# A change to a kernel

A Trainium2 kernel in raw Bass. Each change is traced through the code before it is run; then its result is given, and at the end why.

## The inputs

From the reference program:

~~~python
kernel_name = 'mk_adj_preln_d2_adj_r2_6a01e2'
_drawn_inputs = setup_inputs
def setup_inputs(seed: int=0):
    np.random.seed(seed)
    _w = jnp.asarray
    def _rec_inputs():
        import jax
        import jax.numpy as jnp
        _gk = jax.random.key(seed)
        x = -0.0005207 + 1.001 * jax.random.normal(jax.random.fold_in(_gk, 1), (8192, 128), jnp.float32)
        _a = jax.random.bernoulli(jax.random.fold_in(_gk, 2), 0.000488281, (8192, 8192))
        _a = jnp.logical_or(_a, jnp.swapaxes(_a, -1, -2))
        _a = jnp.logical_or(_a, jnp.eye(8192, dtype=bool))
        adj = _a.astype(jnp.int32)
        return (x, adj)
    x, adj = _rec_inputs()
    def _L0_gnn_setup():
        import jax, jax.numpy as jnp
        import numpy as np
        ALPHA = 0.2
        NEG_INF = -9000000000000000.0
        key = jax.random.key(seed)
        k1, k2, k3, k4 = jax.random.split(key, 4)
        N, F_in, F_out = (4096, 128, 128)
        x = jax.random.normal(k1, (N, F_in), dtype=jnp.float32)
        adj = jax.random.randint(k2, (N, N), 0, 2, dtype=jnp.int32)
        W = jax.random.normal(k3, (F_in, F_out), dtype=jnp.float32) * (1.0 / np.sqrt(F_in))
        a = jax.random.normal(k4, (2 * F_out, 1), dtype=jnp.float32) * 0.05
        return {'x': x, 'adj': adj, 'W': W, 'a': a}
    _L0_gnn_all = _L0_gnn_setup()
    _L0_gnn_in = {k: v for k, v in _L0_gnn_all.items() if k in ('W', 'a')}
    del _L0_gnn_all
    def _L1_gnn_setup():
        import math
        import jax, jax.numpy as jnp
        import numpy as np
        N = 4096
        F_IN = 128
        F_OUT = 128
        key = jax.random.key(seed)
        ks = jax.random.split(key, 9)
        s = 1.0 / math.sqrt(F_IN)
        return {'x': jax.random.normal(ks[0], (N, F_IN), dtype=jnp.float32), 'adj': jax.random.randint(ks[1], (N, N), 0, 2, dtype=jnp.int32), 'Wq': jax.random.uniform(ks[2], (F_OUT, F_IN), jnp.float32, -s, s), 'bq': jax.random.uniform(ks[3], (F_OUT,), jnp.float32, -s, s), 'Wk': jax.random.uniform(ks[4], (F_OUT, F_IN), jnp.float32, -s, s), 'bk': jax.random.uniform(ks[5], (F_OUT,), jnp.float32, -s, s), 'Wv': jax.random.uniform(ks[6], (F_OUT, F_IN), jnp.float32, -s, s), 'bv': jax.random.uniform(ks[7], (F_OUT,), jnp.float32, -s, s)}
    _L1_gnn_all = _L1_gnn_setup()
    _L1_gnn_in = {k: v for k, v in _L1_gnn_all.items() if k in ('Wq', 'bq', 'Wk', 'bk', 'Wv', 'bv')}
    del _L1_gnn_all
    return {'x': x, 'adj': adj, 'L0_gnn_W': _L0_gnn_in['W'], 'L0_gnn_a': _L0_gnn_in['a'], 'L1_gnn_Wq': _L1_gnn_in['Wq'], 'L1_gnn_bq': _L1_gnn_in['bq'], 'L1_gnn_Wk': _L1_gnn_in['Wk'], 'L1_gnn_bk': _L1_gnn_in['bk'], 'L1_gnn_Wv': _L1_gnn_in['Wv'], 'L1_gnn_bv': _L1_gnn_in['bv']}
def setup_inputs(seed=0):
    import zlib
    import numpy as np
    out = dict(_drawn_inputs(seed))
    spreads = {}
    factors = {'L1_gnn_Wq': 4.857, 'L1_gnn_bq': 8.0, 'L1_gnn_Wk': 4.468, 'L1_gnn_bk': 8.0}
    for name, (base, spread) in spreads.items():
        noise = np.random.default_rng([zlib.crc32(name.encode()), seed]).standard_normal(out[name].shape)
        drawn = base * np.exp(spread * noise) if base else spread * noise
        out[name] = jnp.asarray(drawn.astype(out[name].dtype))
    for name, factor in factors.items():
        out[name] = (out[name] * factor).astype(out[name].dtype)
    return out
~~~

## The kernel

This version passes the check below. Parts that the changes do not touch are left out, as marked.

~~~python
from contextlib import ExitStack
import concourse.bass as bass
from concourse import mybir
P = 128
F32 = mybir.dt.float32
F16 = mybir.dt.float16
BF16 = mybir.dt.bfloat16
I32 = mybir.dt.int32
U32 = mybir.dt.uint32
U16 = mybir.dt.uint16
ALU = mybir.AluOpType
ACT = mybir.ActivationFunctionType
# ... lines 13 to 20 left out
DEPTH = 3
ROUND = 1.5 * 2 ** 29
SLOTS = 24
REGULAR = 6
OVER = SLOTS - REGULAR
OWN = 1 + REGULAR
CHUNKS = 3
ROWS = OWN + CHUNKS
QCOLS = CHUNKS * 128
GROUP = 4
QUARTERS = 4
# ... lines 32 to 37 stand in the diff
    T = N // P
    G = T // GROUP
    SCALE = float(D) ** -0.5
    DE = D + 1
    QUARTER = N // QUARTERS
    x_tiles = x.rearrange("(t p) d -> p t d", p=P)
    out_tiles = out.rearrange("(t p) d -> p t d", p=P)
    col = lambda v: v.rearrange("(p o) -> p o", o=1)
    table0 = nc.dram_tensor("table0", [N + 1, WIDTH], F32, kind="Internal").ap()
    table1 = nc.dram_tensor("table1", [N + 1, D], F32, kind="Internal").ap()
    with ExitStack() as ctx:
        ARENA = 53000
        arena = ctx.enter_context(nc.sbuf_tensor("arena", [P, ARENA], F32))
# ... lines 51 to 53 left out
        def place(shape, dt=F32):
            count = 1
            for n in shape:
                count *= n
            words = -(-count * (2 if dt in (BF16, F16, U16) else 4) // 4)
# ... lines 59 to 64 left out
            v = v[:, 0:count]
# ... lines 66 to 70 left out
        X = place([T, D])
# ... lines 72 to 95 left out
        slot_all = place([T, CHUNKS])
        pad_all = place([T, 1 + SLOTS], BF16)
        iota_q = place([CHUNKS])
        iota_over = place([OVER])
        iota_odd = place([QCOLS], F16)
        mine = place([GROUP, QCOLS])
        dist = place([2, QCOLS], F16)
        hot = place([GROUP, CHUNKS, OVER])
        owned_list = place([GROUP, CHUNKS, DEALT])
# ... lines 105 to 108 left out
        weighted = place([CHUNKS, P])
# ... lines 110 to 113 left out
        slot_e = place([2, CHUNKS, OVER])
        S = place([2, 1 + SLOTS])
        neg_max = place([2, 1])
        gap = place([2, CHUNKS])
# ... lines 118 to 145 left out
        upto = place([P], BF16)
# ... lines 147 to 160 left out
        over16 = place([2], BF16)
        dealt = place([GROUP, DEALT])
        e10 = place([ROWS])
        picked = place([CHUNKS, OVER])
        ww = place([D + 2])
        stage = place([GROUP, D])
# ... lines 167 to 202 left out
        wrsum = place([1])
        wrrec = place([1])
        wAT = place([P])
        wz = place([D])
        wzneg = place([D])
        wzexp = place([D])
        wzpos = place([D])
        bank = lambda n: psum[:, n, :]
        V = [bank(0), bank(1)]
        deal_ps = [bank(2 + k)[:, 0:CHUNKS * DEALT].rearrange("p (c k) -> p c k", c=CHUNKS) for k in range(2)]
# ... lines 213 to 219 stand in the diff
        own_ps = [bank(k)[:, 0:CHUNKS * P].rearrange("p (c q) -> p c q", c=CHUNKS) for k in range(2)]
        uq_ps = [bank(2 + k)[:, 0:CHUNKS * DE].rearrange("p (c d) -> p c d", c=CHUNKS) for k in range(2)]
        h_col_ps = bank(7)[:, 0:P]
        u_ps = bank(7)[:, 128:128 + DE]
        accT_ps = [bank(4 + k)[:, 256:256 + P] for k in range(2)]
        o_ps = [bank(4 + k)[:, 384:384 + D] for k in range(2)]
        consts_in = sem("consts_in")
        x_in = [sem(f"x_in{k}") for k in range(4)]
        diag_in = sem("diag_in")
        pool_consts = sem("pool_consts")
# ... lines 230 to 251 left out
        top_done = sem("top_done")
        decoded = sem("decoded")
# ... lines 254 to 256 left out
        count_done = sem("count_done")
        count_kept = sem("count_kept")
        ends_done = sem("ends_done")
        split_done = sem("split_done")
        in_step = sem("in_step")
        mine_done = sem("mine_done")
        deal_done = sem("deal_done")
# ... lines 264 to 266 left out
        owned_done = sem("owned_done")
# ... lines 268 to 296 left out
        shift_done = sem("shift_done")
        stage_done = sem("stage_done")
        table1_in = sem("table1_in")
# ... lines 300 to 344 left out
        w_o_done = sem("w_o_done")
        w_z_done = sem("w_z_done")
        w_zneg_done = sem("w_zneg_done")
        w_zpos_done = sem("w_zpos_done")
        w_zexp_done = sem("w_zexp_done")
        w_y_done = sem("w_y_done")
        w_x_done = sem("w_x_done")
        WCH = 512
        WCHUNKS = N // WCH
        PER_QUARTER = max(QUARTER // WCH, 1)
        WTILES = WCH // P
# ... lines 356 to 363 stand in the diff
            return not isinstance(t, int) or 0 <= t - lag < T
        def at_least(eng, what, n):
            if not isinstance(n, int) or n > 0:
                eng.wait_ge(what, n)
        def unrolled(body, end):
            for g in range(end):
                body(g)
        def bodies(eng, body, lo, hi, end):
            for g in range(lo):
                body(g)
            with eng.Fori(lo, hi) as g:
# ... lines 375 to 381 left out
        def groups(eng, body):
            body(0, True, G == 1)
            with eng.Fori(1, G - 1) as g:
                body(g, False, False)
            body(G - 1, False, True)
        one = lambda v: v.rearrange("p (o k) -> p o k", o=1)
        @block.sync
        def _(sp):
            for k in range(4):
                sp.dma_start(X[:, 16 * k:16 * k + 16, :], x_tiles[:, 16 * k:16 * k + 16, :]).then_inc(x_in[k], 16)
            def load_adj(tile, k, q):
                sp.dma_start(adj_sb[:, k, q, :], adj[bass.ds(tile * P, P), q * QUARTER:(q + 1) * QUARTER])\
                  .then_inc(adj_in[k][q], 16)
            for n, w in enumerate((W, Wq, Wk, Wv)):
                sp.dma_start(weights[:, n, :], w).then_inc(consts_in, 16)
            for n, v in enumerate((a[0:D, :], a[D:2 * D, :], col(bq), col(bk))):
                sp.dma_start(cols[:, n:n + 1], v).then_inc(consts_in, 16)
            sp.dma_start(bvrow[0:1, :], bv.rearrange("(o d) -> o d", o=1)).then_inc(consts_in, 16)
            for n in range(2):
                for q in range(QUARTERS):
                    load_adj(n, n, q)
            def load_group(g):
                for b in range(GROUP):
                    s = g * GROUP + b
                    if live(s, -2):
# ... lines 407 to 413 stand in the diff
            bodies(sp, load_group, 4, 15, 19)
            sp.wait_ge(flag_done, 1)
            whole = sp.value_load(flag[0:1, 0:1], min_val=0, max_val=1)
            with sp.If(whole > 0):
                sp.wait_ge(x_done, T)
                sp.wait_ge(stage_done, T)
                sp.wait_ge(table1_in, 16 * G)
                sp.dma_start(X[:, :, :], x_tiles).then_inc(w_x_again, 16)
                for layer in range(2):
                    def load_whole(t, first):
                        for q in range(QUARTERS):
# ... lines 425 to 428 left out
                            sp.dma_start(wadj[:, q, :], adj[bass.ds(t * P, P), q * QUARTER:(q + 1) * QUARTER])\
# ... lines 430 to 432 left out
                sp.dma_start(out_tiles, X[:, :, :]).then_inc(out_written, 16)
                sp.wait_ge(out_written, 16)
            with sp.Else():
                sp.wait_ge(table1_in, 16 * G)
                def write_out(g):
                    sp.wait_ge(x_done, T + (g + 1) * GROUP)
                    sp.dma_start(out_tiles[:, bass.ds(g * GROUP, GROUP), :], X[:, bass.ds(g * GROUP, GROUP), :])\
                      .then_inc(out_written, 16)
                def own_rows(g):
                    for b in range(GROUP):
                        t = g * GROUP + b
                        sp.wait_ge(summed, T + t - 3)
                        sp.dma_start(Gt[:, b, 0, 0:D], table1[bass.ds(t * P + 1, P), :]).then_inc(self_in[b], 16)
                    if not isinstance(g, int) or g >= 2:
                        write_out(g - 2)
                bodies(sp, own_rows, 2, G, G)
                write_out(G - 2)
                write_out(G - 1)
                sp.wait_ge(out_written, 16 * G)
        @block.gpsimd
        def _(pool):
            small = dict(channel_multiplier=0, allow_small_or_imprecise_dtypes=True)
            scratch_u, scratch_p, scratch_q = hT[:, 0, 0:P], h_rows.rearrange("p a b d -> p (a b d)"), mine[:, 0, :]
# ... lines 456 to 472 left out
            nc.gpsimd.iota(iota_q[:, :], pattern=[[P, CHUNKS]], base=0, channel_multiplier=1,
# ... lines 474 to 484 left out
            for v in range(T):
# ... lines 486 to 488 left out
                for c in range(ROWS - 1):
                    pool.indirect_dma_start(Gt[:, v % GROUP, c + 1, :], None, table0,
                                            bass.IndirectOffsetOnAxis(idx_all[:, v, c:c + 1], 0))\
# ... lines 492 to 494 left out
            with pool.If(whole > 0):
                for layer in range(2):
                    with pool.Fori(0, WCHUNKS) as i:
                        pool.wait_ge(w_h_done, (i + 1) * WTILES + layer * T)
                        nc.gpsimd.tensor_copy(wH[:, bass.ds(i * WTILES, WTILES), :], wstage[:, :, :]).then_inc(w_h_kept, 1)
                    pool.wait_ge(w_ht_done, (layer + 1) * WCHUNKS)
                    def copy_rows(i, first):
                        if layer or not first:
                            pool.wait_ge(w_u_done, i + layer * T)
                        nc.gpsimd.tensor_copy(wrows[:, :], wHT[:, bass.ds(i * P, P)]).then_inc(w_rows_done, 1)
                    counted(pool, T, copy_rows)
            with pool.Else():
# ... lines 507 to 509 left out
                pool.wait_ge(table1_in, 16 * G)
                for t in range(T):
                    pool.wait_ge(summed, T + t - 3)
                    for c in range(ROWS - 1):
                        pool.indirect_dma_start(Gt[:, t % GROUP, c + 1, 0:D], None, table1,
                                                bass.IndirectOffsetOnAxis(idx_all[:, t, c:c + 1], 0))\
                            .then_inc(rows_in[t % GROUP], 16)
        @block.vector
        def _(dve):
# ... lines 519 to 525 left out
            nc.vector.tensor_copy(upto[:, :], hT[:, 0, 0:P]).then_inc(dve_consts, 1)
            nc.vector.tensor_scalar(iota_odd[:, :], mine[:, 0, :], 2.0, 1.0, ALU.mult, ALU.add).then_inc(dve_consts, 1)
# ... lines 528 to 531 left out
            for k in range(GROUP):
                nc.vector.tensor_copy(dealt[:, k, 0:P], ident[:, :]).then_inc(dve_consts, 1)
# ... lines 534 to 541 left out
            def hide_diag(tile, k):
                nc.vector.tensor_scalar(off_diag[:, k, :], ident16[:, :], neg_diag[:, bass.ds(tile, 1)], None, ALU.mult)\
# ... lines 544 to 561 left out
            for k in range(4):
                dve.wait_ge(x_in[k], 16)
                for n in range(16 * k, 16 * k + 16):
                    nc.vector.bn_stats(stats0[:, n, :], X[:, n, :]).then_inc(stats0_done, 1)
# ... lines 566 to 590 left out
            def keep_rows(i):
# ... lines 592 to 594 left out
                at_least(dve, table0_in[i % 4], 16 * (i // 4))
# ... lines 596 to 603 left out
            def decode(pair, k, tile):
                step = [0]
                def done(ins):
                    ins.then_inc(decoded, 1)
                    step[0] += 1
                def after(n):
                    dve.wait_ge(decoded, DECODE * pair + n)
                flat = words[:, k, :, :].rearrange("p n w -> p (n w)")
                high = lambda v: v.bitcast(U16).rearrange("p (n w h) -> p n w h", n=2, h=2)[:, :, :, 1]
                dve.wait_ge(top_done, tile + 2)
                done(nc.vector.tensor_scalar(moved[:, :], flat, ROUND, None, ALU.add))
                after(1)
                done(nc.vector.tensor_scalar(rounded[:, :], moved[:, :], -ROUND, None, ALU.add))
                after(2)
                done(nc.vector.tensor_single_scalar(tops[:, 0, :].bitcast(I32), rounded.bitcast(I32), 0x7F800000,
                                                    ALU.bitwise_and))
                done(nc.vector.tensor_tensor(node_base[:, :], flat, rounded[:, :], ALU.subtract))
                after(3)
                done(nc.vector.tensor_tensor(bits[:, 0, :], rounded[:, :], tops[:, 0, :], ALU.subtract))
                after(4)
                done(nc.vector.tensor_tensor(node_base.rearrange("p (n w) -> p n w", n=2), node_base.rearrange("p (n w) -> p n w", n=2),
                                             one(part_c).to_broadcast([P, 2, WORDS]), ALU.add))
                after(5)
                done(nc.vector.tensor_single_scalar(tops[:, 1, :].bitcast(I32), bits[:, 0, :].bitcast(I32), 0x7F800000,
                                                    ALU.bitwise_and))
                after(6)
                done(nc.vector.scalar_tensor_tensor(out=cand[:, :, 0:WORDS], in0=high(tops[:, 0, :]), scalar=4.0,
                                                    in1=node_base.rearrange("p (n w) -> p n w", n=2), op0=ALU.mult, op1=ALU.add))
                after(7)
                done(nc.vector.tensor_tensor(bits[:, 1, :], bits[:, 0, :], tops[:, 1, :], ALU.subtract))
                after(9)
                done(nc.vector.tensor_single_scalar(tops[:, 2, :].bitcast(I32), bits[:, 1, :].bitcast(I32), 0x7F800000,
                                                    ALU.bitwise_and))
                after(10)
                done(nc.vector.scalar_tensor_tensor(
                    out=second.rearrange("p n a w -> p n (a w)"),
                    in0=tops[:, 1:DEPTH, :].rearrange("p n w -> p (n w)").bitcast(U16)
                    .rearrange("p (n w h) -> p n w h", n=DEPTH - 1, h=2)[:, :, :, 1], scalar=4.0,
                    in1=one(node_base).to_broadcast([P, DEPTH - 1, 2 * WORDS]), op0=ALU.mult, op1=ALU.add))
                assert step[0] == DECODE, step
            def list_tile(tile, pair):
                k, to = tile % 2, dealt[:, tile % GROUP, LISTED:LISTED + SLOTS]
                dve.wait_ge(decoded, DECODE * (pair + 1))
                nc.vector.max(cand[:, k, WORDS:WORDS + 8], second[:, :, k, :]).then_inc(second_done, 1)
                dve.wait_ge(second_done, tile + 1)
                now = cand[:, k, :]
                for n in range(SLOTS // 8):
                    nc.vector.max(to[:, 8 * n:8 * n + 8], now).then_inc(list_top, 1)
                    if n + 1 < SLOTS // 8:
                        dve.wait_ge(list_top, SLOTS // 8 * tile + n + 1)
                        nc.vector.match_replace(cand2[:, n, :], to[:, 8 * n:8 * n + 8], now, -200000.0).then_inc(list_rest, 1)
                        dve.wait_ge(list_rest, (SLOTS // 8 - 1) * tile + n + 1)
                        now = cand2[:, n, :]
            def count(tile, r, pair):
                at = bass.ds(tile, 2)
                dve.wait_ge(list_top, SLOTS // 8 * (tile + 2))
                nc.vector.tensor_scalar(is_listed[:, :, :], dealt[:, r:r + 2, LISTED:LISTED + SLOTS], 0.0, None, ALU.is_gt)\
                  .then_inc(count_done, 1)
                dve.wait_ge(count_done, 4 * pair + 1)
                nc.vector.tensor_reduce(count_all[:, at], is_listed[:, :, :], AX.X, ALU.add).then_inc(count_done, 1)
                dve.wait_ge(count_done, 4 * pair + 2)
                nc.vector.tensor_scalar(over16[:, :], count_all[:, at], -float(REGULAR), 0.0, ALU.add, ALU.max)\
                  .then_inc(count_done, 1)
                nc.vector.tensor_scalar(len_all[:, at], count_all[:, at], -float(REGULAR), 0.0, ALU.add, ALU.max)\
                  .then_inc(count_done, 1)
                nc.vector.tensor_copy(dealt[:, r:r + 2, P:DEALT:DEALT - 1 - P], self_s1[:, at, :]).then_inc(count_kept, 1)
            def split(tile, r, pair):
                at = bass.ds(tile, 2)
                dve.wait_ge(ends_done, pair + 1)
                nc.vector.tensor_tensor(dealt[:, r:r + 2, LISTED + SLOTS], ends_ps, over16[:, :], ALU.subtract).then_inc(split_done, 1)
                nc.vector.scalar_tensor_tensor(out=mid_all[:, at], in0=ends_ps, scalar=-2.0, in1=over16[:, :],
                                               op0=ALU.mult, op1=ALU.add).then_inc(split_done, 1)
                nc.vector.tensor_scalar(end_all[:, at], ends_ps, 1.0, None, ALU.mult).then_inc(split_done, 1)
            def mark(v, b):
                dve.wait_ge(dist_done, v + 1)
                nc.vector.tensor_scalar(mine[:, b, :], dist[:, b % 2, :], len_all[:, v:v + 1], None, ALU.is_lt)\
                  .then_inc(mine_done, 1)
            PICK_STEPS = 5
            def pick(v, b):
                ps = owned_list[:, b, :, :]
                at = bass.ds(v, 1)
                cut = lambda w: w.rearrange("p o (c k) -> p (o c) k", k=1)
                def after(n):
                    dve.wait_ge(pick_done, PICK_STEPS * v + n)
                over = LISTED + REGULAR
                dve.wait_ge(owned_done, v + 1)
                nc.vector.tensor_tensor(slot_all[:, at, :], one(iota_q), one(ps[:, :, LISTED + SLOTS]), ALU.subtract)\
                  .then_inc(pick_done, 1)
                nc.vector.tensor_scalar(pad_all[:, at, :], one(dealt[:, b, P:LISTED + SLOTS]), 0.0, NEG, ALU.is_le, ALU.mult)\
                  .then_inc(pick_done, 1)
                after(1)
                nc.vector.tensor_tensor(hot[:, b, :, :], one(iota_over).to_broadcast([P, CHUNKS, OVER]),
                                        cut(slot_all[:, at, :]).to_broadcast([P, CHUNKS, OVER]), ALU.is_equal)\
                  .then_inc(pick_done, 1)
                after(3)
                nc.vector.tensor_tensor(picked[:, :, :], hot[:, b, :, :], ps[:, :, over:LISTED + SLOTS], ALU.mult)\
                  .then_inc(pick_done, 1)
                after(4)
                nc.vector.tensor_reduce(dealt[:, b, over:over + CHUNKS], picked[:, :, :], AX.X, ALU.add).then_inc(pick_done, 1)
                after(5)
                nc.vector.tensor_scalar(idx_all[:, v, :], dealt[:, b, LISTED:over + CHUNKS], 0.0, float(N), ALU.max, ALU.min)\
                  .then_inc(idx_done, 1)
# ... lines 706 to 721 left out
            def maxima(tt, k):
# ... lines 723 to 726 left out
                nc.vector.tensor_reduce(neg_max[:, k, :], S[:, k, :], AX.X, ALU.max, negate=True).then_inc(max_done, 1)
# ... lines 728 to 730 left out
            def weigh(tt, k, r):
                dve.wait_ge(p_done, 2 * tt + 2)
                dve.wait_ge(owned_done, tt + 1)
# ... lines 734 to 752 left out
            def finish(w, tt, k):
                at = bass.ds(w, 1)
                at_least(dve, x_done, tt - 1)
# ... lines 756 to 759 left out
                nc.vector.scalar_tensor_tensor(out=X[:, at, :], in0=y[:, k:k + 1, :], scalar=-1.0, in1=X[:, at, :],
                                               op0=ALU.add, op1=ALU.add).then_inc(x_done, 1)
            def measure(w, b):
                dve.wait_ge(x_done, w + 1)
                nc.vector.bn_stats(stats[:, b, :], X[:, bass.ds(w, 1), :]).then_inc(stats_done, 1)
# ... lines 765 to 777 left out
            def polish(g):
# ... lines 779 to 783 left out
                nc.vector.scalar_tensor_tensor(out=m_sq[:, :], in0=m_var[:, :], scalar=EPS, in1=m_sq[:, :],
                                               op0=ALU.add, op1=ALU.mult).then_inc(moment1, 1)
                after(7)
                nc.vector.tensor_scalar(m_sq[:, :], m_sq[:, :], -0.5, 1.5, ALU.mult, ALU.add).then_inc(moment1, 1)
                after(8)
                at_least(dve, stage_done, g * GROUP)
                nc.vector.tensor_tensor(m_rstd[:, :], m_root[:, :], m_sq[:, :], ALU.mult).then_inc(moment1, 1)
                after(9)
                nc.vector.scalar_tensor_tensor(out=m_shift[:, :], in0=m_sum[:, :], scalar=-0.5, in1=m_rstd[:, :],
                                               op0=ALU.mult, op1=ALU.mult).then_inc(shift_done, 1)
            def survey(g):
# ... lines 795 to 802 stand in the diff
                    if live(t, LATE):
# ... lines 804 to 811 stand in the diff
                        elif n < OWN and live(t, DONE):
# ... lines 813 to 818 stand in the diff
                        total(w, w % 2, D + 3)
                    if t < 3:
                        for i in range(12 * t, min(12 * t + 12, UNITS)):
                            keep_turned(i)
                            if i:
# ... lines 824 to 831 stand in the diff
                            decode(pair, pair % 2, t - 1)
# ... lines 833 to 847 stand in the diff
                        dve.wait_ge(bad_summed, 1)
                        nc.vector.tensor_scalar(flag[0:1, :], bad_ps, 0.5, None, ALU.is_gt).then_inc(flag_done, 1)
            def judge():
                dve.wait_ge(mask_done, QUARTERS * T)
                dve.wait_ge(split_done, 3 * PAIRS)
                nc.vector.tensor_reduce(sums[:, :], sum_all[:, :, :], AX.X, ALU.add).then_inc(bad_done, 1)
                nc.vector.tensor_tensor(counts[:, :], count_all[:, :], self_s1[:, :, 0], ALU.add).then_inc(bad_done, 1)
                nc.vector.tensor_scalar(is_over[:, :], end_all[:, :], float(QCOLS), None, ALU.is_gt).then_inc(bad_done, 1)
                dve.wait_ge(bad_done, 2)
                nc.vector.tensor_tensor(sums[:, :], sums[:, :], counts[:, :], ALU.not_equal).then_inc(bad_done, 1)
                nc.vector.tensor_scalar(is_bare[:, :], counts[:, :], 1.0, None, ALU.is_lt).then_inc(bad_done, 1)
                dve.wait_ge(bad_done, 5)
                nc.vector.tensor_reduce(bad[:, 0:1], sums[:, :], AX.X, ALU.max).then_inc(bad_done, 1)
                nc.vector.tensor_reduce(bad[:, 1:2], is_over[:, :], AX.X, ALU.max).then_inc(bad_done, 1)
                nc.vector.tensor_reduce(bad[:, 2:3], is_bare[:, :], AX.X, ALU.max).then_inc(bad_done, 1)
                dve.wait_ge(bad_done, 8)
                nc.vector.tensor_reduce(bad_row[:, :], bad[:, :], AX.X, ALU.max).then_inc(bad_done, 1)
# ... lines 865 to 867 left out
            with dve.If(whole > 0):
                def moments(nth):
                    with dve.Fori(0, T) as i:
                        dve.sem_inc(in_step, 1)
                        nc.vector.bn_stats(stats_w[:, bass.ds(i, 1), :], X[:, bass.ds(i, 1), :]).then_inc(w_stats_done, 1)
# ... lines 873 to 889 left out
                for layer in range(2):
# ... lines 891 to 896 left out
                    with dve.Fori(0, WCHUNKS) as i:
                        dve.wait_ge(w_h_turned, i + 1 + layer * WCHUNKS)
                        nc.vector.tensor_copy(wHT[:, bass.ds(i * WCH, WCH)], wpsT[0]).then_inc(w_ht_done, 1)
                    with dve.Fori(0, T) as i:
# ... lines 901 to 923 left out
                        nc.vector.tensor_reduce(wnmax[:, :], wpmax[:, :], AX.X, ALU.max).then_inc(w_pmax_done, 1)
# ... lines 925 to 941 left out
                        nc.vector.tensor_tensor(X[:, bass.ds(i, 1), :], X[:, bass.ds(i, 1), :],
                                                wzpos.rearrange("p (o d) -> p o d", o=1), ALU.add).then_inc(w_x_done, 1)
            with dve.Else():
                def prepare(t, b):
                    at = bass.ds(t, 1)
                    nc.vector.tensor_tensor(hot[:, b, :, :], one(iota_over).to_broadcast([P, CHUNKS, OVER]),
                                            slot_all[:, at, :].rearrange("p o (c k) -> p (o c) k", k=1)
                                            .to_broadcast([P, CHUNKS, OVER]), ALU.is_equal).then_inc(hot_done, 1)
                    dve.wait_ge(dist_done, T + t + 1)
                    nc.vector.tensor_scalar(mine[:, b, :], dist[:, b % 2, :], len_all[:, at], None, ALU.is_lt)\
                      .then_inc(mine_done, 1)
# ... lines 953 to 956 left out
                def score1(u, b, k, n):
                    dve.wait_ge(rows_in[b], 16 * (ROWS - 1) * n)
                    dve.wait_ge(self_in[b], 16 * (n - G))
                    dve.wait_ge(own_done, u + 1)
                    for c in range(CHUNKS):
# ... lines 962 to 971 left out
                def attend(g):
                    for b in range(GROUP):
# ... lines 974 to 978 left out
                        if live(t, 2):
                            score1(t - 2, r, k, G + g + (b - 2) // GROUP + 1)
# ... lines 981 to 997 left out
                unrolled(attend, G + 1)
        @block.scalar
        def _(act):
# ... lines 1001 to 1005 left out
            def read_quarter(tile, k, q, nth):
                act.wait_ge(adj_in[k][q], 16 * nth)
                nc.scalar.activation(mask[:, k, q * QUARTER:(q + 1) * QUARTER], adj_sb[:, k, q, :], ACT.Relu,
                                     accum_out=sum_all[:, bass.ds(tile, 1), q:q + 1].rearrange("p o c -> p (o c)"))\
                  .then_inc(mask_done, 1)
            def start_rows(i):
                at_least(act, h_turned, i - 1)
                for n in range(2):
                    m = 2 * i + n
                    nc.scalar.activation(h_rows[:, i % 2, n, :], X[:, m, :], ACT.Relu, bias=shift[:, m:m + 1],
# ... lines 1016 to 1026 left out
            def post(tt, k, src):
                act.wait_ge(rinv_done, tt + 1)
                nc.scalar.activation(pos[:, k, :], src, ACT.Relu, scale=rinv[:, k, :])
# ... lines 1030 to 1034 left out
                act.wait_ge(gap_done, tt + 1)
                nc.scalar.activation(p10[:, k, OWN:ROWS], gap[:, k, :], ACT.Exp).then_inc(p_done, 1)
            def survey(g):
                for b in range(GROUP):
                    t = g * GROUP + b
                    u, v, w = t - LATE, t - PICK, t - DONE
                    def quarter(q):
                        m = t + 2 if q == 0 else t + 1
                        if m < T:
                            if q == 0:
                                act.wait_ge(packed, m - 1)
# ... lines 1046 to 1056 stand in the diff
                        nc.scalar.activation(owned_list[:, v % GROUP, :, :], deal_ps[v % 2], ACT.Identity).then_inc(owned_done, 1)
                    if live(t, LATE):
                        prob_rows(u, u % 2)
                    if live(t, DONE):
                        post(w, w % 2, acc_sb[:, w % 2, 0:D])
                    if live(t, NORM):
                        o = t - NORM
                        at_least(act, self_turned, o - GROUP + 1)
                        nc.scalar.activation(Gt[:, o % GROUP, 0, 0:D], X[:, o, :], ACT.Relu, bias=shift[:, o:o + 1],
                                             scale=rstd[:, o:o + 1]).then_inc(self_h_done, 1)
                    if live(t, TURN):
                        o = t - TURN
                        act.wait_ge(self_turned, o + 1)
                        at_least(act, self_done, o)
                        nc.scalar.activation(self_hT[:, :], self_turned_ps[o % 2], ACT.Identity).then_inc(self_hT_done, 1)
                    quarter(3)
# ... lines 1073 to 1089 stand in the diff
            act.wait_ge(flag_done, 1)
            whole = act.value_load(flag[0:1, 0:1], min_val=0, max_val=1)
            with act.If(whole > 0):
                def rows_h(m, to, signal):
                    nc.scalar.activation(to, X[:, bass.ds(m, 1), :], ACT.Relu, bias=shift_w[:, bass.ds(m, 1)],
                                         scale=rstd_w[:, bass.ds(m, 1)]).then_inc(signal, 1)
                for layer in range(2):
                    base = layer * T
                    def freed(i, layer=layer):
                        act.wait_ge(w_h_kept, i + layer * WCHUNKS)
                        act.wait_ge(w_h_turned, i + layer * WCHUNKS)
# ... lines 1101 to 1103 left out
                    def stage_group(g, first, last):
# ... lines 1105 to 1129 left out
            with act.Else():
                def weigh_owners(tt, k, r):
                    act.wait_ge(p_done, 2 * tt + 2)
                    act.wait_ge(owned_done, tt + 1)
                    act.wait_ge(acc_done, tt)
                    for c in range(CHUNKS):
                        last = nc.scalar.activation(weighted[:, c, :], owned[:, r, c, :], ACT.Identity,
                                                    scale=p10[:, k, OWN + c:OWN + c + 1])
                    last.then_inc(weighted_done, 1)
                act.wait_ge(mine_done, T)
                measure_spans(0)
                def attend(g):
                    for b in range(GROUP):
                        t = g * GROUP + b
                        k = b % 2
                        if live(t, -1):
                            if t >= 1:
                                act.wait_ge(mine_done, T + t)
# ... lines 1148 to 1152 left out
                        if live(t, 1):
                            act.wait_ge(own_done, t)
                            nc.scalar.activation(owned[:, (b - 1) % GROUP, :, :], own_ps[(b - 1) % 2], ACT.Identity)\
                              .then_inc(owned_done, 1)
# ... lines 1157 to 1164 left out
                        if live(t, 4):
                            act.wait_ge(o_done, t - 3)
                            nc.scalar.activation(pos[:, k, :], o_ps[k], ACT.Relu)
# ... lines 1168 to 1171 left out
                unrolled(attend, G + 1)
        @block.tensor
        def _(pe):
# ... lines 1175 to 1193 left out
            def pack_end(tile, k, n, seg):
                pe.wait_ge(off_done, tile + 1)
                hide = shifted[:, seg, :] if isinstance(seg, int) else \
                    shifted[:, bass.ds(seg, 1), :].rearrange("p o d -> p (o d)")
# ... lines 1198 to 1202 left out
            def turn_rows(i):
                at_least(pe, hT_done, i - 1)
                pe.wait_ge(h_done, 2 * i + 2)
                for n in range(2):
                    last = nc.tensor.transpose(bank(2 + i % 2)[:, n * P:(n + 1) * P],
                                               h_rows[:, i % 2, n, :], ident[:, :])
                last.then_inc(h_turned, 1)
            def project_rows(i):
                pe.wait_ge(hT_done, i + 1)
                at_least(pe, wh_kept, i - 1)
                for n in range(2):
                    last = nc.tensor.matmul(bank(4 + i % 2)[:, n * (D + 2):(n + 1) * (D + 2)], hT[:, i % 2, n * P:(n + 1) * P],
                                            ww[:, :], start=True, stop=True)
                last.then_inc(wh_done, 1)
            def scatter(tt, k, r):
                pe.wait_ge(slot_e_done, tt + 1)
                pe.wait_ge(owned_done, tt + 1)
                for c in range(CHUNKS):
                    last = nc.tensor.matmul(by_slot_ps[k], owned[:, r, c, :], slot_e[:, k, c, :], start=(c == 0),
                                            stop=(c == CHUNKS - 1))
                last.then_inc(scattered, 1)
            def spread_max(tt, k, r):
                pe.wait_ge(max_done, tt + 1)
                for c in range(CHUNKS):
                    last = nc.tensor.matmul(max_ps[k][:, c:c + 1], mine[:, r, c * P:(c + 1) * P], neg_max[:, k, :],
                                            start=True, stop=True)
                last.then_inc(max_spread, 1)
            def sum_up(tt, k, r, width):
                pe.wait_ge(weighted_done, tt + 1)
                for c in range(CHUNKS):
                    last = nc.tensor.matmul(acc_ps[k][:, 0:width], weighted[:, c, :], Gt[:, r, OWN + c, 0:width],
                                            start=(c == 0), stop=(c == CHUNKS - 1))
                last.then_inc(acc_done, 1)
            def survey(g):
                for b in range(GROUP):
                    t = g * GROUP + b
# ... lines 1239 to 1251 stand in the diff
                    if live(t, TURN):
                        o = t - TURN
                        pe.wait_ge(self_h_done, o + 1)
                        at_least(pe, summed, o - 2)
                        nc.tensor.transpose(self_turned_ps[o % 2], Gt[:, o % GROUP, 0, 0:D], ident[:, :]).then_inc(self_turned, 1)
# ... lines 1257 to 1262 stand in the diff
                        pack(t + 1, (b + 1) % 2, range(8, SEGS))
                        pack_end(t + 1, (b + 1) % 2, (b + 1) % GROUP, g + (b + 1) // GROUP)
                    if t < 3:
                        for i in range(12 * t, min(12 * t + 12, UNITS)):
                            turn_rows(i)
                            if i:
                                project_rows(i - 1)
                        if t == 2:
                            project_rows(UNITS - 1)
                    if live(t, TURN):
                        o = t - TURN
                        pe.wait_ge(self_hT_done, o + 1)
                        if o >= 1:
                            pe.wait_ge(e_done, 3 * (o - 1) + 1)
# ... lines 1277 to 1285 stand in the diff
                        nc.tensor.matmul(bank(2)[:, 480:481], ones[:, 0:P], bad_row[:, :], start=True, stop=True)\
                          .then_inc(bad_summed, 1)
            unrolled(survey, 19)
            pe.wait_ge(flag_done, 1)
            whole = pe.value_load(flag[0:1, 0:1], min_val=0, max_val=1)
            with pe.If(whole > 0):
                for layer in range(2):
                    base = layer * T
                    def turn_chunk(i, first):
                        pe.wait_ge(w_h_done, (i + 1) * WTILES + base)
                        if layer or not first:
                            pe.wait_ge(w_ht_done, i + layer * WCHUNKS)
                        for n in range(WTILES):
                            last = nc.tensor.transpose(wpsT[0][:, n * P:(n + 1) * P], wstage[:, n, :], ident[:, :])
                        last.then_inc(w_h_turned, 1)
# ... lines 1301 to 1303 left out
                    with pe.Fori(0, T) as i:
# ... lines 1305 to 1316 left out
                        def weigh(c):
                            pe.wait_ge(w_pt_done, WCHUNKS * t + c + 1)
                            for n in range(WTILES):
                                last = nc.tensor.matmul(bank(4)[:, 0:P], wH[:, c * WTILES + n, :],
                                                        wPT[:, c % 2, n * P:(n + 1) * P], start=(c == 0 and n == 0),
                                                        stop=(c == WCHUNKS - 1 and n == WTILES - 1))
                            last.then_inc(w_pt_used, 1)
                        for c in range(WCHUNKS):
                            if c >= 2:
                                pe.wait_ge(w_pt_done, WCHUNKS * t + c - 1)
                            for n in range(WTILES):
                                at = c * WCH + n * P
                                last = nc.tensor.transpose(wpsT[c % 2][:, n * P:(n + 1) * P], wS[:, at:at + P], ident[:, :])
                            last.then_inc(w_p_turned, 1)
# ... lines 1331 to 1338 left out
            with pe.Else():
                def attend(g):
                    for b in range(GROUP):
                        t = g * GROUP + b
                        r, k = (b - 2) % GROUP, b % 2
                        if live(t, 3):
                            at_least(pe, post_done, T + t - 4)
# ... lines 1346 to 1349 left out
                        if live(t, 1):
                            j, m = (b - 1) % GROUP, (b - 1) % 2
                            pe.wait_ge(mine_done, T + t)
                            pe.wait_ge(u_kept, t)
                            for c in range(CHUNKS):
                                mine_c = mine[:, j, c * P:(c + 1) * P]
                                nc.tensor.matmul(own_ps[m][:, c, :], mine_c, ident[:, :], start=True, stop=True)
                                last = nc.tensor.matmul(uq_ps[m][:, c, :], mine_c, u_row[:, j, P:], start=True, stop=True)
                            last.then_inc(own_done, 1)
                        if live(t, 0):
                            pe.wait_ge(self_in[b], 16 * (g + 1))
                            at_least(pe, u_kept, t)
# ... lines 1362 to 1373 left out
                unrolled(attend, G + 1)
# ... lines 1375 to 1393 left out
~~~

## The check

Each version is built for the chip and then run in the instruction-level simulator with its race detector on. The run must end, and the outputs must be finite and agree with the reference within bounds. A version can fail by a data race, a semaphore race, a deadlock, NaN or inf, wrong values, a read of memory that it has not written, or a refusal by the build. The simulator fills memory that was never written with NaN and refuses most reads of bytes that still belong to an earlier tile.

## Change 1, to the kernel above

~~~diff
--- before.py
+++ after.py
@@ -32,6 +32,7 @@
 WIDTH = 132
 LISTED = 129
 DEALT = 155
+MARK = 4
 def two_layer_graph_attention(nc, x, adj, W, a, Wq, bq, Wk, bk, Wv, bv, out):
     N, D = x.shape
     assert D == P and N == SEGS * 512
@@ -213,7 +214,7 @@
         acc_ps = [bank(4), bank(5)]
         by_slot_ps = [bank(6)[:, 32 * k:32 * k + OVER] for k in range(2)]
         max_ps = [bank(6)[:, 64 + 8 * k:64 + 8 * k + CHUNKS] for k in range(2)]
-        ends_ps = bank(7)[:, 0:2]
+        ends_ps = bank(6)[:, 96:98]
         bad_ps = bank(2)[0:1, 480:481]
         self_ps = [bank(7)[:, 4 + (D + 2) * k:4 + (D + 2) * (k + 1)] for k in range(2)]
         self_turned_ps = [bank(5 - k)[:, 256:256 + P] for k in range(2)]
@@ -356,8 +357,8 @@
         wpsS = [bank(0), bank(1)]
         wpsT = [bank(2), bank(3)]
         block = ctx.enter_context(nc.Block())
-        PICK, LATE, DONE = 3, 6, 7
-        NORM, TURN = 4, 5
+        PICK, LATE, DONE = 2, 5, 6
+        NORM, TURN = 3, 4
         PAIRS = T // 2
         UNITS = T // 2
         def live(t, lag):
@@ -407,7 +408,7 @@
                         for q in range(QUARTERS):
                             sp.wait_ge(mask_done, QUARTERS * s + q + 1)
                             load_adj(s + 2, b % 2, q)
-                    if b == 2 and (not isinstance(g, int) or 0 <= g - 3 < G):
+                    if b == 1 and (not isinstance(g, int) or 0 <= g - 3 < G):
                         sp.wait_ge(stage_done, (g - 2) * GROUP)
                         sp.dma_start(table1[1:N + 1, :].rearrange("(t p) d -> p t d", p=P)
                                      [:, bass.ds((g - 3) * GROUP, GROUP), :], stage[:, :, :]).then_inc(table1_in, 16)
@@ -795,8 +796,6 @@
                 for b in range(GROUP):
                     t = g * GROUP + b
                     u, v, w = t - LATE, t - PICK, t - DONE
-                    if b % 2 and live(t, 3):
-                        split(t - 3, (t - 3) % GROUP, (t - 3) // 2)
                     if live(t, -1):
                         at_least(dve, packed, t)
                         hide_diag(t + 1, (b + 1) % 2)
@@ -804,8 +803,8 @@
                         score0(u, u % 2, u % GROUP, u // GROUP + 1)
                     if live(t, DONE):
                         weigh(w, w % 2, w % GROUP)
-                    if live(t, PICK):
-                        mark(v, v % GROUP)
+                    if b % 2 == 0 and live(t, PICK):
+                        split(v, v % GROUP, v // 2)
                     for n in range(PARTS):
                         if n == 0 and live(t, DONE):
                             add_self(w, w % 2)
@@ -813,6 +812,8 @@
                             add_slot(w, w % 2, w % GROUP, n, D + 3)
                         if live(t, 0):
                             extract(t, b, n)
+                        if n == MARK and live(t, PICK):
+                            mark(v, v % GROUP)
                     if live(t, LATE):
                         maxima(u, u % 2)
                     if live(t, DONE):
@@ -824,8 +825,6 @@
                                 keep_rows(i - 1)
                         if t == 2:
                             keep_rows(UNITS - 1)
-                    if live(t, PICK):
-                        pick(v, v % GROUP)
                     if live(t, 1):
                         pair = (t - 1) // 2
                         if b % 2:
@@ -833,15 +832,23 @@
                         list_tile(t - 1, pair)
                         if b % 2 == 0:
                             count(t - 2, (t - 2) % GROUP, pair)
+                    if live(t, PICK):
+                        pick(v, v % GROUP)
                     if live(t, DONE):
                         finish(w, w, w % 2)
                         measure(w, w % GROUP)
                     if live(t, LATE):
                         below(u, u % 2)
-                    if b == 3 and 0 <= g - 2 < G:
+                    if b == 2 and 0 <= g - 2 < G:
                         polish(g - 2)
-                    if b == 2 and 0 <= g - 2 < G:
+                    if b == 1 and 0 <= g - 2 < G:
                         moments(g - 2)
+                    if b % 2 and live(t, 0):
+                        pair = t // 2
+                        decode(pair, pair % 2, t - 1)
+                        list_tile(t - 1, pair)
+                        list_tile(t, pair)
+                        count(t - 1, (t - 1) % GROUP, pair)
                     if t == T + 3:
                         judge()
                     if t == T + 5:
@@ -1046,11 +1053,11 @@
                             read_quarter(m, m % 2, q, m // 2 + 1)
                     if live(t, DONE):
                         prob_over(w, w % 2)
+                    quarter(1)
                     if live(t, PICK):
                         act.wait_ge(split_done, 3 * (v // 2 + 1))
                         at_least(act, mine_done, v - 1)
                         measure_spans(v)
-                    quarter(1)
                     quarter(2)
                     if live(t, PICK):
                         act.wait_ge(deal_done, v + 1)
@@ -1073,17 +1080,18 @@
                     if t < 3:
                         for i in range(12 * t, min(12 * t + 12, UNITS)):
                             start_rows(i)
-                    if b == 3 and 0 <= g - 2 < G:
+                    if b == 2 and 0 <= g - 2 < G:
                         act.wait_ge(moment1, 9 * (g - 2) + 5)
                         nc.scalar.activation(m_root[:, :], m_var[:, :], ACT.Ln, bias=eps[:, 0:1]).then_inc(root_done, 1)
                         act.wait_ge(root_done, 2 * (g - 2) + 1)
                         nc.scalar.activation(m_root[:, :], m_root[:, :], ACT.Exp, scale=-0.5).then_inc(root_done, 1)
-                    if b < 2 and 0 <= g - 3 < G:
-                        if b == 0:
-                            act.wait_ge(shift_done, g - 2)
-                            at_least(act, table1_in, 16 * (g - 3))
-                        for n in (2 * b, 2 * b + 1):
-                            nc.scalar.activation(stage[:, n:n + 1, :], X[:, bass.ds((g - 3) * GROUP + n, 1), :], ACT.Relu,
+                    f = g - 2 if b == 3 else g - 3
+                    if b in (0, 3) and 0 <= f < G:
+                        if b == 3:
+                            act.wait_ge(shift_done, f + 1)
+                            at_least(act, table1_in, 16 * f)
+                        for n in ((0, 1) if b == 3 else (2, 3)):
+                            nc.scalar.activation(stage[:, n:n + 1, :], X[:, bass.ds(f * GROUP + n, 1), :], ACT.Relu,
                                                  bias=m_shift[:, n:n + 1], scale=m_rstd[:, n:n + 1]).then_inc(stage_done, 1)
                     quarter(0)
             unrolled(survey, 19)
@@ -1239,13 +1247,9 @@
                     u, v, w = t - LATE, t - PICK, t - DONE
                     if live(t, LATE):
                         scatter(u, u % 2, u % GROUP)
-                    if live(t, PICK):
-                        pe.wait_ge(mine_done, v + 1)
-                        at_least(pe, owned_done, v - 1)
-                        for c in range(CHUNKS):
-                            last = nc.tensor.matmul(deal_ps[v % 2][:, c, :], mine[:, v % GROUP, c * P:(c + 1) * P],
-                                                    dealt[:, v % GROUP, :], start=True, stop=True)
-                        last.then_inc(deal_done, 1)
+                    if b % 2 == 0 and live(t, PICK):
+                        pe.wait_ge(count_done, 4 * (v // 2 + 1))
+                        nc.tensor.matmul(ends_ps, upto[:, :], over16[:, :], start=True, stop=True).then_inc(ends_done, 1)
                     if live(t, DONE):
                         at_least(pe, summed, w - 1)
                         sum_up(w, w % 2, w % GROUP, D + 3)
@@ -1257,6 +1261,13 @@
                     if live(t, -1):
                         at_least(pe, top_done, t)
                         pack(t + 1, (b + 1) % 2, range(0, 8))
+                    if live(t, PICK):
+                        pe.wait_ge(mine_done, v + 1)
+                        at_least(pe, owned_done, v - 1)
+                        for c in range(CHUNKS):
+                            last = nc.tensor.matmul(deal_ps[v % 2][:, c, :], mine[:, v % GROUP, c * P:(c + 1) * P],
+                                                    dealt[:, v % GROUP, :], start=True, stop=True)
+                        last.then_inc(deal_done, 1)
                     if live(t, LATE):
                         spread_max(u, u % 2, u % GROUP)
                     if live(t, -1):
@@ -1277,9 +1288,6 @@
                         if o >= 2:
                             pe.wait_ge(chained, OWN * (o - 2) + 1)
                         nc.tensor.matmul(self_ps[o % 2], self_hT[:, :], ww[:, :], start=True, stop=True).then_inc(self_done, 1)
-                    if b % 2 == 0 and live(t, 2):
-                        pe.wait_ge(count_done, 4 * (t // 2))
-                        nc.tensor.matmul(ends_ps, upto[:, :], over16[:, :], start=True, stop=True).then_inc(ends_done, 1)
                     if t == T + 4:
                         pe.wait_ge(bad_done, 9)
                         pe.wait_ge(owned_done, T)
~~~

### Trace

1. Hunks in order.
- `MARK = 4`: a new constant, the extract part after which `mark` is issued.
- `ends_ps` moves from bank 7 columns 0:2 to bank 6 columns 96:98.
- `PICK, LATE, DONE` go from 3, 6, 7 to 2, 5, 6, and `NORM, TURN` from 4, 5 to 3, 4.
- Sync: the `table1` store moves from b == 2 to b == 1.
- Vector: `split(t - 3)` at odd b goes; `split(v)` at even b comes; `mark` moves into the parts loop; `pick` moves below the `live(t, 1)` block; `polish` and `moments` move one tile earlier; a new block at odd b calls `decode`, `list_tile` twice and `count`.
- Scalar: `quarter(1)` precedes `measure_spans`; the root moves to b == 2; staging goes to b == 3 (two tiles) and the following b == 0 (two tiles).
- Tensor: the ends matmul moves near the top of the trip; the deal moves below the first half of `pack`.

2. `ends_ps` in bank 6, columns 96:98. Neighbours there in the survey are `by_slot_ps` (ending at 32 + 18 = 50) and `max_ps` (64 to 75), so no column overlaps with these. Can Tensor write bank 6 while Vector reads the ends? At even t Tensor issues `scatter(u)`, then the ends matmul, and MATMULs complete in program order. `split` waits `ends_done`, so both are complete. The next bank 6 write is `spread_max`, after `max_done` from `maxima(u)`, which follows `split` and `mark` on Vector, and also after the deal, which waits `mine_done`. The read is enclosed for that trip. `start=True` clears the written-bits of bank 6, which matters only for an open group; the scatter chain has closed with `stop` before it. Nothing is found here.

3. Polish timing. At b == 1, t = 4g + 1, `finish` has handled w = t - 6 = 4g - 5, the last tile of group g - 2. `moments(g - 2)` therefore has its four tiles. `polish(g - 2)` at b == 2 waits `stage_done` ≥ 4(g - 2); group g - 3 gets its last two rows at b == 0 of group g. The root at b == 2 and the stage at b == 3 follow. The store at group g, b == 1 waits (g - 2)·4, which is met by the Scalar work of b == 0. This closes.

4. Cycle among `mark`, deal and pack? `mark(v)` in trip t needs `dist_done`, from `measure_spans(v)` after `quarter(1)`, which itself waits on a load. `measure_spans` needs `split_done` 3·(v//2 + 1). For v = 0, t = 2: the ends matmul waits `count_done` 4. The new block at t = 1 gives `count(0, 0, 0)`, four increments, so the chain starts. Tensor's deal then waits `mine_done`; Scalar's `deal_done` wait comes after `quarter(2)`. Tensor's first half of `pack(t + 1)` precedes the deal, and the second half needs quarters that Scalar reads after it. No cycle appears in the printed lines; the bodies of `pack` and `extract` are left out.

5. The Vector block at odd b. Question: does the new block replace the old one? The old block is
`if live(t, 1):` / `pair = (t - 1) // 2` / `if b % 2:` / `decode(pair, pair % 2, t - 1)` / `list_tile(t - 1, pair)` / `if b % 2 == 0:` / `count(t - 2, ...)`.
The diff carries its lines as context, and the `decode` line stands printed between two hunks. Only `pick` above it is deleted. The last Vector hunk counts 15 old lines: 13 context and 2 replaced. The new file has 23, which is 15 + 2 for `pick` + 6 for the block. So the old block stays and the new one is added to it.

6. Trip t = 1 (g = 0, b = 1), by hand. Old block: pair = 0, `decode(0, 0, 0)`. It makes 11 `done` calls (moved, rounded, tops 0, node_base, bits 0, node_base again, tops 1, cand, bits 1, tops 2, second), so `decoded` ends at 11, taking `DECODE` as 11, as `assert step[0] == DECODE` requires. Each `after(n)` waits `decoded` ≥ n, which is meaningful on this first pass. `list_tile(0, 0)` follows, waiting `decoded` ≥ 11.
New block: `live(1, 0)` holds, pair = 1 // 2 = 0, and `decode(0, 0, 0)` runs again. Now `decoded` is already 11. The call writes `moved`, then `after(1)` waits `decoded` ≥ 1, met long ago, then
`nc.vector.tensor_scalar(rounded[:, :], moved[:, :], -ROUND, ...)`
reads `moved`. Nothing waits for the second write of `moved`.

7. Does Vector queue order save that read? The Trainium skill, on the Vector engine, says that the flush between operations does not make a same-engine read-after-write safe, and that stale reads were measured. The waits in `decode` are there for that, and all of the second pass's waits are already satisfied. So `moved` → `rounded`, `rounded` → `tops`, `tops` → `bits` and `node_base` → `cand` are each unordered pairs, from t = 1 on. The `top_done` ≥ 2 wait at the start concerns `extract` and does not cover them.

8. Later trips. The second `list_tile(0, 0)` waits `second_done` ≥ 1 and `list_top` ≥ 1, also met by the first call, so `match_replace` reads `to` unordered. At t = 2 the old block makes the list for tile 1 again and calls `count(0, 0, 0)`: `count_done` goes from 4 to 8. At t = 4 the ends matmul for pair 1 waits `count_done` ≥ 8, already reached through pair 0's repeat, so it no longer waits for pair 1's `over16`, written by `count` at t = 3.

9. A cross-engine pair as well. At t = 4, after `mark(2)` raises `mine_done` to 3, Tensor's deal reads `dealt[:, 2, :]`, all 155 columns. Vector meanwhile reaches the old `count(2, 2, 1)`, whose `tensor_copy` writes `dealt[:, 2:4, P:DEALT:DEALT - 1 - P]`, columns 128 and 154. `pick(2)`, whose `owned_done` wait would order it, now comes after. At t = 2 the row-turning waits may cover the same pair; at t = 4 they have ended.

10. Could a hang come first? The repeated calls only add increments, and every wait quoted is a `wait_ge`, so surplus counts release waits early and hold none. The increments on `decoded` and `count_done` all come from Vector in its own order, so the loss is of ordering between memory accesses. No new operand is illegal: the added calls are existing operations on existing buffers.

11. Weighing. The moved schedule, the bank 6 placement and the staging shift hold where printed. The repeated `decode` at t = 1 is certain on every schedule and is met first; its values would repeat the first pass if executed in order, so the detector's finding on `moved` precedes any numeric error. The stale `count_done` at t = 4 and the `dealt` overwrite come later. The forecast is a data race on the Vector engine's scratch buffers.

Verdict before the run: it fails with a data race (chance of passing: 4 in 100).

### Result

The version failed with a data race.

~~~text
RaceCondition: Single-core race (core 0)
READ(arena) without proper synchronization with prior op WRITE(arena) which is DVE instruction #225, but this READ is only synchronized with DVE instructions through #223.
Prior Instruction I-4786 : DVE TensorScalarPtr wait:S[top_done]>=2 out=[dt.float32@arena_set+49816:[[53000, 128], [1, 128]]] in=[dt.float32@arena_set+49560:[[53000, 128], [1, 128]], 805306368] op0=AluOpType.add reverse0=False op1=AluOpType.bypass reverse1=False apply_transpose=False is_tensor_scalar_addr=False is_scalar_tensor_tensor=False is_tensor_tensor_scan=False negate_second_output=False  update:S[decoded]++1
Current Instruction I-4788 : DVE TensorScalarPtr wait:S[decoded]>=1 out=[dt.float32@arena_set+49944:[[53000, 128], [1, 128]]] in=[dt.float32@arena_set+49816:[[53000, 128], [1, 128]], -805306368] op0=AluOpType.add reverse0=False op1=AluOpType.bypass reverse1=False apply_transpose=False is_tensor_scalar_addr=False is_scalar_tensor_tensor=False is_tensor_tensor_scan=False negate_second_output=False  update:S[decoded]++1
~~~

## Trying a fix

Steps 5 to 8 found this: I-4786 is the repeated `decode`'s write of `moved` at 49816, I-4788 its read under a stale `decoded` >= 1. The repair must supply one decode, listing and count per pair; deleting the old block keeps the earlier schedule and also cures the repeated counts.

~~~diff
--- before.py
+++ after.py
@@ -826,11 +826,4 @@
                         if t == 2:
                             keep_rows(UNITS - 1)
-                    if live(t, 1):
-                        pair = (t - 1) // 2
-                        if b % 2:
-                            decode(pair, pair % 2, t - 1)
-                        list_tile(t - 1, pair)
-                        if b % 2 == 0:
-                            count(t - 2, (t - 2) % GROUP, pair)
                     if live(t, PICK):
                         pick(v, v % GROUP)
~~~

Each pair is now decoded once, so `decoded`, `list_top` and `count_done` again match their waits: `count` of pair 0 at t = 1 gives the 4 that the ends matmul awaits at t = 2. It also precedes the deals of its tiles. What remains is the rest of the moved schedule, above all the ends matmul, which may write bank 6 while `maxima` likely reads `by_slot_ps` there, and left-out waits tuned to the old lags. Chance of passing: 85 in 100.

The patched version passed the check.

The run confirms that one decode, listing and count per pair satisfies the check. The patch cures the fault and gives up nothing of the change: the new block at odd `b` stays. It was not run on a chip. Two doubts in the forecast, a `maxima` read of `by_slot_ps` beside the ends matmul and waits tuned to old lags, guess at left-out lines. If the first holds, issuing that matmul before `scatter` would likely mend it; this was not run.

## Why change 1 failed

A wait for a count orders a read only while that count cannot be reached without the write it stands for. The thresholds in `decode` are absolute numbers for a pair, so they hold for one call per pair. Before the change the `live(t, 1)` block made that one call.

Vector queue order alone does not make a read after a write safe, by the Vector engine page of the Trainium skill. On a chip the reported pair likely does little, since the repeat recomputes the same values; the repeated `count` is worse, as `over16` may be old at t = 4.

The trace in hindsight. The forecast was right; steps 5 to 7 decided it.

Step 2 is false in "the next bank 6 write is `spread_max`": with `LATE` 5 no `spread_max` runs at t = 2 or 4; after t = 2 the next is the ends matmul of t = 4. The columns named in step 2 still do not overlap.

Step 9's "row-turning waits may cover" is a guess. Step 4 rests on left-out `pack` and `extract`. Its "quarters that Scalar reads after it", if the deal is meant, does not hold of `quarter(2)`, which Scalar issues before its `deal_done` wait; only `quarter(3)` of that tile comes later, and this adds no cycle.

The second faults of steps 8 and 9 come from the old block's calls, so the patched version has neither. Its pass shows no fault of bank 6, staging or deadlock in the simulator; it does not show that the ends matmul and `maxima` stay apart in bank 6 on a chip.

To carry over. When a change moves a block of work to an earlier trip, check that the old call is deleted as well: a repeated helper whose waits use absolute counts finds them already met, so its own steps lose their order.
